# A change to a kernel

A Trainium2 kernel in raw Bass. Each change is traced through the code before it is run; then its result is given, and at the end why.

## The inputs

The reference program's inputs, by name, type and shape:

~~~text
L0_attn_z: float32 [4, 1024, 256]
L0_attn_ln_scale: float32 [256]
L0_attn_ln_bias: float32 [256]
L0_attn_w_qkv: float32 [256, 768]
L0_attn_w_proj: float32 [256, 256]
L0_attn_b_proj: float32 [256]
L0_ffn_index_b: int32 [512]
L0_ffn_index_t: int32 [512]
L0_ffn_sw1: float32 [128, 256]
L0_ffn_sb1: float32 [128]
L0_ffn_sw2: float32 [128, 256]
L0_ffn_sb2: float32 [128]
L0_ffn_sw3: float32 [256, 128]
L0_ffn_sb3: float32 [256]
L0_ffn_s_ln_g: float32 [128]
L0_ffn_s_ln_b: float32 [128]
L0_ffn_sg_w: float32 [1, 256]
L0_ffn_sg_b: float32 [1]
L0_ffn_eg_w: float32 [8, 256]
L0_ffn_eg_b: float32 [8]
L0_ffn_exp_bias: float32 [8]
L0_ffn_ew1: float32 [8, 128, 256]
L0_ffn_eb1: float32 [8, 128]
L0_ffn_ew2: float32 [8, 128, 256]
L0_ffn_eb2: float32 [8, 128]
L0_ffn_ew3: float32 [8, 256, 128]
L0_ffn_eb3: float32 [8, 256]
L0_ffn_sel_ln_g: float32 [128]
L0_ffn_sel_ln_b: float32 [128]
~~~

## The kernel

This version passes the check below. Parts that the changes do not touch are left out, as marked.

~~~python
from contextlib import ExitStack
import concourse.bass as bass
from concourse import mybir
P = 128
B, N, D = 4, 1024, 256
H, HD = 16, 16
E, F = 8, 128
M = 512
NT = N // P
KD = D // P
EPS = 1e-5
GH = 4
G = H // GH
HALF = 512
NH = N // HALF
HU = G * NH
QT = HALF // P
NPART = 6
KR = NPART * HD
KM = KR + 2
VW = 32
STEPS = HU * NT
LEAD = 12
SLOTS = STEPS + LEAD + 3
K_PARTS = [0, 1, 2, 0, 1, 0]
Q_PARTS = [0, 0, 0, 1, 1, 2]
MT = M // P
def attention_ring_order():
    order = []
    for slot in range(SLOTS):
        if slot < STEPS:
            order += [("max", slot, j) for j in range(4)]
        if slot % 8 == 1 and 0 <= slot // 8 - 1 < HU:
            order.append(("mt", slot // 8 - 1))
        e = slot - LEAD
        if e >= 0 and e % 8 == 2 and 0 <= e // 8 - 1 < HU:
            order.append(("ot", e // 8 - 1))
    return order
ATT = attention_ring_order()
R_V = 0
R_ATT = R_V + NT // 2
R_PROJ = R_ATT + len(ATT)
R_FFN = R_PROJ + NT // 2
R_BATCH = R_FFN + NT
S_ZT = 0
S_QK = S_ZT + KD
S_ATT = S_QK + 2 * KD
S_AT = S_ATT + 2 * STEPS
S_XT = S_AT + KD
S_UT = S_XT + KD
S_BATCH = S_UT + 1
def build(nc, x, ln_params, w_q, w_k, w_v, w_proj, b_proj, index_b, index_t, sw12, sb12, sw3, sb3,
          hidden_ln, gate_w, gate_b, exp_bias, ew12, ebias12, ew3, eb3, out):
    f32, bf16, i32, u32 = mybir.dt.float32, mybir.dt.bfloat16, mybir.dt.int32, mybir.dt.uint32
    ALU, ACT, AX = mybir.AluOpType, mybir.ActivationFunctionType, mybir.AxisListType
    x1_dram = nc.dram_tensor("x1_scratch", [B * N, D], f32, kind="Internal").ap()
# ... lines 57 to 60 left out
    with ExitStack() as ctx:
        def sb(name, shape, dt=f32):
            return ctx.enter_context(nc.sbuf_tensor(name, shape, dt))
        def sem(name):
            return ctx.enter_context(nc.semaphore(name))
# ... lines 66 to 69 left out
        x1 = sb("x1", [P, NT, D])
        hid = sb("hid", [P, NT, D])
        anat = sb("anat", [P, NT, D])
        act = anat[:, :, 0:F]
        qkf = sb("qkf", [P, 2, N])
        resid = sb("resid", [P, N])
        parts = sb("parts", [P, 2, 3, N], bf16)
        qp = sb("qp", [P, NH, H, HALF], bf16)
        kp = sb("kp", [P, H, N], bf16)
        vaug = sb("vaug", [P, NT, H, VW])
        prob = sb("prob", [P, 2, GH, HALF])
        oT = sb("oT", [P, 2, HALF])
        wq = sb("wq", [P, KD, D])
        wk = sb("wk", [P, KD, D])
        wv = sb("wv", [P, KD, D])
        wp = sb("wp", [P, KD, D])
        w12 = sb("w12", [P, KD, 2 * F])
        w3 = sb("w3", [P, D])
        wg = sb("wg", [P, KD, 1 + E])
        bproj = sb("bproj", [P, D])
        b12 = sb("b12", [P, 2 * F])
        b3 = sb("b3", [P, D])
        bgate = sb("bgate", [P, 1 + E])
        bexp = sb("bexp", [P, E])
        eb12 = sb("eb12", [E, 2 * F])
        ebo = sb("ebo", [E, D])
        lnp = sb("lnp", [P, 2, KD])
        hln = sb("hln", [P, 4])
        epsc = sb("epsc", [P, 1])
        ident = sb("ident", [P, P])
        pick = sb("pick", [E, E, P])
        iota = sb("iota", [P, E])
        iotai = sb("iotai", [P, E], i32)
        mx = sb("mx", [P, 2, GH * QT * 2])
        nm = sb("nm", [P, 2, GH * QT])
        mp = sb("mp", [GH * QT, 2, 2, P], bf16)
        rsum = sb("rsum", [P, QT * GH])
        st6 = sb("st6", [P, NT, 6])
        LN = ["z", "y", "x", "u", "f"]
        mv = {k: sb("mv_" + k, [P, NT, 2]) for k in LN}
        lv = {k: sb("lv_" + k, [P, NT]) for k in LN}
        rstd = {k: sb("rstd_" + k, [P, NT]) for k in LN}
        lv2, rstd2, rr, vn = (sb(n, [P, NT]) for n in ("lv2", "rstd2", "rr", "vn"))
        r12, shift = (sb(n, [P, NT]) for n in ("r12", "shift"))
        idx_in = sb("idx_in", [P, 2, MT], i32)
        idxf = sb("idxf", [P, 2, MT])
        idxn = sb("idxn", [P, 2, MT])
        idx = sb("idx", [P, MT], i32)
        gate = sb("gate", [P, MT, 1 + E])
        gexp = sb("gexp", [P, MT, 1 + E])
        gsel = sb("gsel", [P, MT, E])
        top8 = sb("top8", [P, MT, 8])
        topi = sb("topi", [P, MT, 8], u32)
        topf = sb("topf", [P, MT])
        onehot = sb("onehot", [P, MT, E])
        ohs = sb("ohs", [P, MT, E])
        sc2 = sb("sc2", [P, MT, 2])
        ex2 = sb("ex2", [P, MT, 2])
        sum2 = sb("sum2", [P, MT])
        wt2 = sb("wt2", [P, MT, 2])
        ohT = qkf[0:E, 0, 0:M]
        bc = prob[:, :, :, :].rearrange("p a g n -> p (a g) n")
        xm = qp[:, :, :, :].rearrange("p a h n -> p (a h n)").bitcast(f32)\
            .rearrange("p (k e m) -> p k e m", k=KD, e=E)
        kflat = kp[:, :, :].rearrange("p h n -> p (h n)").bitcast(f32)
        we12 = kflat[:, 0:KD * E * 2 * F].rearrange("p (k e f) -> p k e f", k=KD, e=E)
        we3 = kflat[:, KD * E * 2 * F:KD * E * 2 * F + E * D].rearrange("p (e d) -> p e d", e=E)
        zm = xm[:, 0, :, :]
        mout = resid[:, 0:D]
        sbuf2 = [ctx.enter_context(nc.psum_tensor(f"sc{i}", [P, 2 * HALF], f32)) for i in range(2)]
        ring = [ctx.enter_context(nc.psum_tensor(f"ring{i}", [P, HALF], f32)) for i in range(3)]
        obank = ctx.enter_context(nc.psum_tensor("obank", [P, HALF], f32))
        s_const = sem("constants_loaded")
        s_made = sem("constants_made")
        s_iota = sem("iota_made")
        s_vset = sem("value_operand_preset")
        s_xin = sem("x_loaded")
        s_full = sem("score_buffer_filled")
        s_free = sem("score_buffer_taken")
        r_full = sem("ring_filled")
        r_free = sem("ring_taken")
        s_stats = {k: sem("stats_" + k) for k in LN}
        s_mean = {k: sem("mean_" + k) for k in LN}
        s_log = {k: sem("log_" + k) for k in LN}
        s_rstd = {k: sem("rstd_of_" + k) for k in LN}
        s_norm = {k: sem("normalized_" + k) for k in LN}
        s_small = sem("small_vector_steps")
        s_vn = sem("variance_of_z")
        s_log2 = sem("log_of_variance_of_z")
        s_rstd2 = sem("second_rstd_of_z")
        s_shift = sem("shift_of_z")
        s_zs = sem("z_scaled")
        s_zb = sem("z_with_bias")
        s_zT = sem("transposed")
        s_first = sem("first_part")
        s_resid = sem("residual_of_first_part")
        s_second = sem("second_part")
        s_third = sem("third_part")
        s_pack = [sem("parts_stacked_even"), sem("parts_stacked_odd")]
        s_hmax = sem("half_unit_maxima")
        s_nm = sem("negated_maxima")
        s_m1 = sem("maxima_first_part")
        s_mrow = [sem("maxima_rows_even"), sem("maxima_rows_odd")]
        s_exp = sem("exponentials_ready")
        s_av = sem("value_product_step")
        s_oT = sem("output_evacuated")
        s_rs = sem("reciprocal_sums")
        s_x1 = sem("x1_ready")
        s_he = sem("hidden_exp")
        s_hc = sem("hidden_chain")
        s_res = sem("result_ready")
        s_x1st = sem("x1_stored")
        s_out = sem("out_stored")
        s_idx = sem("index_steps")
        s_idxin = sem("indices_loaded")
        s_we = sem("expert_weights_loaded")
        s_xg = sem("routed_rows_gathered")
        s_g = sem("gate_steps")
        s_ge = sem("gate_exponentials")
        s_bc = sem("one_hot_spread")
        s_xm = sem("masked_by_expert")
        s_mix = sem("mix_steps")
        s_held = sem("waits_held")
        s_scat = sem("routed_rows_stored")
        block = ctx.enter_context(nc.Block())
        const_loads = [
            (wk[:, :, :], w_k.rearrange("(k p) n -> p k n", p=P)),
            (wq[:, :, :], w_q.rearrange("(k p) n -> p k n", p=P)),
            (lnp[:, :, :], ln_params),
            (bproj[:, :], b_proj.partition_broadcast(P)),
            (wv[:, :, :], w_v.rearrange("(k p) n -> p k n", p=P)),
            (wp[:, :, :], w_proj.rearrange("(k p) n -> p k n", p=P)),
            (w12[:, :, :], sw12.rearrange("(k p) n -> p k n", p=P)),
            (w3[:, :], sw3),
            (wg[:, :, :], gate_w.rearrange("(k p) n -> p k n", p=P)),
            (b12[:, :], sb12.partition_broadcast(P)),
# ... lines 206 to 212 left out
        C_ALL = 16 * len(const_loads)
        @block.sync
        def _(sp):
            sp.dma_start(idx_in[:, 0, :], index_b.rearrange("(p c) -> p c", p=P)).then_inc(s_idxin, 16)
            sp.dma_start(idx_in[:, 1, :], index_t.rearrange("(p c) -> p c", p=P)).then_inc(s_idxin, 16)
            for dst, src in const_loads:
                sp.dma_start(dst, src).then_inc(s_const, 16)
            with sp.Fori(0, B) as b:
                sp.dma_start(x_sb[:, :, :], x_tiles[b, :, :, :]).then_inc(s_xin, 16)
                for c in range(2 * KD):
                    sp.wait_ge(s_third, 2 * KD * b + c + 1)
                    mt = c % KD
                    for r in range(NPART):
                        rows = slice(r * HD, (r + 1) * HD)
                        if c < KD:
                            sp.dma_start(kp[rows, mt * 8:mt * 8 + 8, :], parts[:, c % 2, K_PARTS[r], :])\
                              .then_inc(s_pack[c % 2], 16)
                        else:
                            for h in range(NH):
                                sp.dma_start(qp[rows, h, mt * 8:mt * 8 + 8, :],
                                             parts[:, c % 2, Q_PARTS[r], h * HALF:(h + 1) * HALF])\
                                  .then_inc(s_pack[c % 2], 16)
                for u in range(HU):
                    g, qh = u // NH, u % NH
                    sp.wait_ge(r_free, R_BATCH * b + R_ATT + ATT.index(("mt", u)) + 1)
                    for j in range(2):
                        sp.dma_start(qp[KR + j:KR + j + 1, qh, g * GH:(g + 1) * GH, :],
                                     mp[:, u % 2, j, :]).then_inc(s_mrow[u % 2], 16)
                sp.wait_ge(s_x1, b + 1)
                sp.dma_start(x1_tiles[b, :, :, :], x1[:, :, :]).then_inc(s_x1st, 16)
                sp.wait_ge(s_res, b + 1)
                sp.dma_start(out_tiles[b, :, :, :], hid[:, :, :]).then_inc(s_out, 16)
                sp.wait_ge(s_x1st, 16 * (b + 1))
                sp.wait_ge(s_out, 16 * (b + 1))
                sp.sem_inc(s_held, 1)
            sp.wait_ge(s_av, STEPS * B)
            sp.dma_start(we12, ew12.rearrange("(k p) e f -> p k e f", p=P)).then_inc(s_we, 16)
            sp.dma_start(we3, ew3).then_inc(s_we, 16)
            sp.wait_ge(s_scat, 16 * MT)
        @block.gpsimd
        def _(pool):
            nc.gpsimd.memset(ident[:, :], 0.0)
            nc.gpsimd.memset(pick[:, :, :], 0.0)
            nc.gpsimd.memset(epsc[:, :], EPS)
            nc.gpsimd.iota(iotai[:, :], pattern=[[1, E]], base=0, channel_multiplier=0).then_inc(s_iota, 1)
            pool.wait_ge(s_iota, 1)
            nc.gpsimd.affine_select(out=ident[:, :], in_=ident[:, :], compare_op=ALU.not_equal, fill=1.0,
                                    base=0, pattern=[[-1, P]], channel_multiplier=1)
            nc.gpsimd.affine_select(out=pick[:, :, :], in_=pick[:, :, :], compare_op=ALU.not_equal, fill=1.0,
                                    base=0, pattern=[[-1, E], [0, P]], channel_multiplier=1)\
                .then_inc(s_made, 1)
            pool.wait_ge(s_made, 1)
            nc.gpsimd.memset(kp[KR:KM, :, :], 1.0).then_inc(s_made, 1)
            pool.wait_ge(s_const, C_ALL)
            with pool.Fori(0, B) as b:
                pool.wait_ge(s_shift, b + 1)
                pool.sem_inc(s_held, 1)
                for t in range(NT):
                    ins = nc.gpsimd.tensor_scalar(zb[:, t, :], x_sb[:, t, :], rstd["z"][:, t:t + 1],
                                                  shift[:, t:t + 1], ALU.mult, ALU.add)
                ins.then_inc(s_zs, 1)
                pool.wait_ge(s_zs, b + 1)
                nc.gpsimd.tensor_tensor(zb[:, :, :], zb[:, :, :],
                                        bproj[:, :].rearrange("p (o d) -> p o d", o=1).to_broadcast([P, NT, D]),
                                        ALU.add).then_inc(s_zb, 1)
                for c in range(2 * KD):
                    pool.wait_ge(s_resid, 2 * KD * b + c + 1)
                    pool.sem_inc(s_held, 1)
                    nc.gpsimd.tensor_scalar(parts[:, c % 2, 1, :], resid[:, :], 1.0, 0.0, ALU.mult, ALU.add)\
                        .then_inc(s_second, 1)
                    pool.wait_ge(s_second, 2 * KD * b + c + 1)
                    nc.gpsimd.tensor_tensor(parts[:, c % 2, 2, :], resid[:, :], parts[:, c % 2, 1, :],
                                            ALU.subtract).then_inc(s_third, 1)
            pool.wait_ge(s_x1st, 16 * B)
            pool.wait_ge(s_res, B)
            pool.wait_ge(s_idx, 7)
            for c in range(MT):
                nc.gpsimd.indirect_dma_start(x1[:, c, :], None, x1_dram,
                                             bass.IndirectOffsetOnAxis(ap=idx[:, c:c + 1].bitcast(u32), axis=0))\
                    .then_inc(s_xg, 16)
            pool.wait_ge(s_out, 16 * B)
            pool.wait_ge(s_res, B + 1)
            for c in range(MT):
                nc.gpsimd.indirect_dma_start(out_rows,
                                             bass.IndirectOffsetOnAxis(ap=idx[:, c:c + 1].bitcast(u32), axis=0),
                                             hid[:, c, :], None).then_inc(s_scat, 16)
            pool.wait_ge(s_scat, 16 * MT)
        @block.scalar
        def _(sc):
            def rsqrt(src, log, dst, sem_log, sem_out, n):
                nc.scalar.activation(log, src, ACT.Ln, bias=epsc[:, 0:1]).then_inc(sem_log, 1)
                sc.wait_ge(sem_log, n + 1)
                nc.scalar.activation(dst, log, ACT.Exp, scale=-0.5).then_inc(sem_out, 1)
            def rstd_of(k, n, T):
                sc.wait_ge(s_mean[k], n + 1)
                rsqrt(mv[k][:, 0:T, 1], lv[k][:, 0:T], rstd[k][:, 0:T], s_log[k], s_rstd[k], n)
            def take(base, i):
                sc.wait_ge(s_full, base + i + 1)
                return sbuf2[i % 2]
            def evac_T(base, i, kk, width, scale=1.0, bias=0.0):
                src = take(base, i)
                nc.scalar.activation(zT[:, kk, 0:width], src[:, 0:width], ACT.Identity, scale=scale, bias=bias)\
                    .then_inc(s_free, 1)
            def ffn(base, rbase, i, n, T):
                rstd_of("x", n, T)
                for kk in range(KD):
                    evac_T(base, i + kk, kk, T * P)
                sc.wait_ge(r_free, rbase + R_FFN + NT // 2)
                nc.scalar.activation(act[:, 0:T, :], hid[:, 0:T, 0:F], ACT.Exp, scale=-1.0).then_inc(s_he, 1)
                rstd_of("u", n, T)
                evac_T(base, i + KD, 0, T * P, scale=hln[:, 0:1], bias=hln[:, 1:2])
            sc.wait_ge(s_made, 2)
            sc.wait_ge(s_const, C_ALL)
            with sc.Fori(0, B) as b:
                SB = S_BATCH * b
                rstd_of("z", b, NT)
                sc.wait_ge(s_vn, b + 1)
                rsqrt(vn[:, :], lv2[:, :], rstd2[:, :], s_log2, s_rstd2, b)
                for kk in range(KD):
                    evac_T(SB, S_ZT + kk, kk, N, scale=lnp[:, 0, kk:kk + 1], bias=lnp[:, 1, kk:kk + 1])
                for c in range(2 * KD):
                    src = take(SB, S_QK + c)
                    if c >= 2:
                        sc.wait_ge(s_resid, 2 * KD * b + c - 1)
                        sc.wait_ge(s_pack[c % 2], 16 * 18 * b + 16 * 6)
                    nc.scalar.activation(qkf[:, c % 2, :], src[:, :], ACT.Copy)
                    nc.scalar.activation(parts[:, c % 2, 0, :], src[:, :], ACT.Copy).then_inc(s_free, 1)
                for e in range(STEPS):
                    for a in range(2):
                        src = take(SB, S_ATT + 2 * e + a)
                        if e >= 2 and a == 0:
                            sc.wait_ge(s_av, STEPS * b + e - 1)
                        nc.scalar.activation(prob[:, e % 2, 2 * a:2 * a + 2, :].rearrange("p g n -> p (g n)"),
                                             src[:, :], ACT.Exp, scale=0.25).then_inc(s_free, 1)
                    if e % 8 == 0 and e > 0:
                        u = e // 8 - 1
                        sc.wait_ge(s_av, STEPS * b + 8 * u + 8)
                        nc.scalar.activation(oT[:, u % 2, :], obank[:, :], ACT.Copy).then_inc(s_oT, 1)
                sc.wait_ge(s_av, STEPS * (b + 1))
                nc.scalar.activation(oT[:, (HU - 1) % 2, :], obank[:, :], ACT.Copy).then_inc(s_oT, 1)
                for kk in range(KD):
                    evac_T(SB, S_AT + kk, kk, N)
                rstd_of("y", b, NT)
                ffn(SB, R_BATCH * b, S_XT, b, NT)
                rstd_of("f", b, NT)
            SB = S_BATCH * B
            rstd_of("x", B, MT)
            for kk in range(KD):
                evac_T(SB, kk, kk, M)
            sc.wait_ge(r_free, R_BATCH * B + 1)
            nc.scalar.activation(gexp[:, :, :], gate[:, :, :], ACT.Exp, scale=-1.0).then_inc(s_ge, 1)
            sc.wait_ge(s_g, 8)
            nc.scalar.activation(ex2[:, :, :], sc2[:, :, :], ACT.Exp).then_inc(s_ge, 1)
            for a in range(E // 2):
                src = take(SB, KD + a)
                nc.scalar.activation(bc[:, 2 * a:2 * a + 2, :].rearrange("p e m -> p (e m)"), src[:, :], ACT.Copy)\
                    .then_inc(s_free, 1)
            sc.wait_ge(r_free, R_BATCH * B + 3)
            nc.scalar.activation(act[:, 0:MT, :], hid[:, 0:MT, 0:F], ACT.Exp, scale=-1.0).then_inc(s_he, 1)
            rstd_of("u", B, MT)
            evac_T(SB, KD + E // 2, 0, M, scale=hln[:, 0:1], bias=hln[:, 1:2])
            sc.wait_ge(r_free, R_BATCH * B + 6)
            nc.scalar.activation(act[:, MT:2 * MT, :], hid[:, MT:2 * MT, 0:F], ACT.Exp, scale=-1.0)\
                .then_inc(s_he, 1)
            sc.wait_ge(s_mean["u"], B + 2)
            rsqrt(mv["u"][:, MT:2 * MT, 1], lv["u"][:, MT:2 * MT], rstd["u"][:, MT:2 * MT],
                  s_log["u"], s_rstd["u"], B + 1)
            evac_T(SB, KD + E // 2 + 1, 1, M, scale=hln[:, 2:3], bias=hln[:, 3:4])
            rstd_of("f", B, MT)
        @block.tensor
        def _(pe):
            def open_s(base, i):
                if i >= 2:
                    pe.wait_ge(s_free, base + i - 1)
                return sbuf2[i % 2]
            def open_r(base, i):
                if i >= 3:
                    pe.wait_ge(r_free, base + i - 2)
                return ring[i % 3]
            def transpose_in(base, i, src, T):
                dst = open_s(base, i)
                for t in range(T):
                    ins = nc.tensor.transpose(dst[:, t * P:(t + 1) * P], src[:, t, :], ident[:, :])
                ins.then_inc(s_full, 1)
            def project(base, i, t0, T, w, kd):
                dst = open_r(base, i)
                for t in range(t0, t0 + 2):
                    for k in range(kd):
                        ins = nc.tensor.matmul(dst[:, (t - t0) * D:(t - t0 + 1) * D], zT[:, k, t * P:(t + 1) * P],
                                               w[:, k, :], start=(k == 0), stop=(k == kd - 1))
                ins.then_inc(r_full, 1)
            pe.wait_ge(s_made, 1)
            pe.wait_ge(s_const, C_ALL)
            pe.wait_ge(s_vset, 1)
            w3k = w3[:, :].rearrange("p (o d) -> p o d", o=1)
            with pe.Fori(0, B) as b:
                SB, RB = S_BATCH * b, R_BATCH * b
# ... lines 410 to 423 left out
                for i in range(NT // 2):
                    project(RB, R_V + i, 2 * i, NT, wv, KD)
                pe.wait_ge(s_made, 2)
                pe.wait_ge(s_pack[0], 16 * 18 * (b + 1))
                pe.wait_ge(s_pack[1], 16 * 18 * (b + 1))
                pe.wait_ge(r_free, RB + R_ATT)
                r = R_ATT
                for slot in range(SLOTS):
                    e = slot - LEAD
                    def max_products(js):
                        nonlocal r
                        u = slot // 8
                        g, qh = u // NH, u % NH
                        for j in js:
                            n = (slot % 8) * 4 + j
                            h, qt, kh = g * GH + n // (2 * QT), (n // 2) % QT, n % 2
                            dst = open_r(RB, r)
                            nc.tensor.matmul(dst[:, :], qp[0:KR, qh, h, qt * P:(qt + 1) * P],
                                             kp[0:KR, h, kh * HALF:(kh + 1) * HALF],
                                             start=True, stop=True).then_inc(r_full, 1)
                            r += 1
                    def scores(a):
                        u, kt = e // 8, e % 8
                        g, qh = u // NH, u % NH
                        dst = open_s(SB, S_ATT + 2 * e + a)
                        if kt == 0 and a == 0:
                            pe.wait_ge(s_mrow[u % 2], 32 * (HU // 2 * b + u // 2 + 1))
                        for j in range(2):
                            h = g * GH + 2 * a + j
                            ins = nc.tensor.matmul(dst[:, j * HALF:(j + 1) * HALF],
                                                   kp[0:KM, h, kt * P:(kt + 1) * P], qp[0:KM, qh, h, :],
                                                   start=True, stop=True)
                        ins.then_inc(s_full, 1)
                    def value_product(v):
                        u, kt = v // 8, v % 8
                        g = u // NH
                        if kt == 0 and u > 0:
                            pe.wait_ge(s_oT, HU * b + u)
                        pe.wait_ge(s_free, SB + S_ATT + 2 * v + 2)
                        for i in range(GH):
                            ins = nc.tensor.matmul(obank[i * VW:(i + 1) * VW, :], vaug[:, kt, g * GH + i, :],
                                                   prob[:, v % 2, i, :], start=(kt == 0), stop=(kt == NT - 1))
                        ins.then_inc(s_av, 1)
# ... lines 467 to 504 left out
                pe.wait_ge(s_norm["u"], b + 1)
                transpose_in(SB, S_UT, act, NT)
                pe.wait_ge(s_free, SB + S_UT + 1)
                for i in range(NT // 2):
                    project(RB, R_FFN + NT // 2 + i, 2 * i, NT, w3k, 1)
            SB, RB = S_BATCH * B, R_BATCH * B
# ... lines 511 to 520 left out
            for i in range(MT // 2):
                project(RB, 1 + i, 2 * i, MT, w12, KD)
            pe.wait_ge(s_g, 6)
            dst = open_r(RB, 3)
            for c in range(MT):
# ... lines 526 to 534 left out
            pe.wait_ge(s_norm["u"], B + 1)
            transpose_in(SB, KD + E // 2, act, MT)
            pe.wait_ge(s_we, 32)
            pe.wait_ge(s_xm, 1)
# ... lines 539 to 552 left out
            pe.wait_ge(s_norm["u"], B + 2)
            transpose_in(SB, KD + E // 2 + 1, act[:, MT:2 * MT, :], MT)
            pe.wait_ge(s_xm, 2)
            for i in range(MT // 2):
# ... lines 557 to 563 left out
                ins.then_inc(r_full, 1)
        @block.vector
        def _(ve):
            def take(base, i):
                ve.wait_ge(r_full, base + i + 1)
                return ring[i % 3]
            def stats(k, src, n, t0, T, width):
                for t in range(t0, t0 + T):
                    ins = nc.vector.bn_stats(st6[:, t, :], src[:, t, 0:width])
                ins.then_inc(s_stats[k], 1)
                ve.wait_ge(s_stats[k], n + 1)
                ve.sem_inc(s_held, 1)
                for t in range(t0, t0 + T):
                    ins = nc.vector.bn_aggr(mv[k][:, t, :], st6[:, t, :])
                ins.then_inc(s_mean[k], 1)
            def normalize(k, dst, src, scale, t0, T, width):
                for t in range(t0, t0 + T):
                    ins = nc.vector.tensor_scalar(dst[:, t, 0:width], src[:, t, 0:width], mv[k][:, t, 0:1],
                                                  scale[:, t:t + 1], ALU.subtract, ALU.mult)
                ins.then_inc(s_norm[k], 1)
            def add_bias(base, i, t, dst, bias):
                src = take(base, i)
                return nc.vector.tensor_tensor(dst[:, t:t + 2, :], src[:, :].rearrange("p (t d) -> p t d", t=2),
                                               bias[:, :].rearrange("p (o d) -> p o d", o=1)
                                               .to_broadcast([P, 2, D]), ALU.add).then_inc(r_free, 1)
            def gated(n, h, t0, T):
                a = act[:, t0:t0 + T, :]
                for step, f in enumerate((
                        lambda: nc.vector.tensor_scalar(a, a, 1.0, None, ALU.add),
                        lambda: nc.vector.reciprocal(a, a),
                        lambda: nc.vector.tensor_tensor(a, a, h[:, t0:t0 + T, 0:F], ALU.mult),
                        lambda: nc.vector.tensor_tensor(a, a, h[:, t0:t0 + T, F:2 * F], ALU.mult))):
                    f().then_inc(s_hc, 1)
                    ve.wait_ge(s_hc, 4 * n + step + 1)
            def finish(n, T):
                stats("f", hid, n, 0, T, D)
                ve.wait_ge(s_rstd["f"], n + 1)
                normalize("f", hid, hid, rstd["f"], 0, T, D)
                ve.wait_ge(s_norm["f"], n + 1)
                nc.vector.tensor_tensor(hid[:, 0:T, :], hid[:, 0:T, :], x1[:, 0:T, :], ALU.add)\
                    .then_inc(s_res, 1)
            nc.vector.memset(vaug[:, :, :, :], 0.0).then_inc(s_small, 1)
            ve.wait_ge(s_small, 1)
            nc.vector.memset(vaug[:, :, :, HD:HD + 1], 1.0).then_inc(s_vset, 1)
            ve.wait_ge(s_idxin, 32)
            nc.vector.tensor_copy(idxf[:, :, :], idx_in[:, :, :]).then_inc(s_idx, 1)
            ve.wait_ge(s_idx, 1)
            nc.vector.tensor_scalar(idxn[:, 0, :], idxf[:, 0, :], 0.0, float(B), ALU.is_lt, ALU.mult)
            nc.vector.tensor_scalar(idxn[:, 1, :], idxf[:, 1, :], 0.0, float(N), ALU.is_lt, ALU.mult)\
                .then_inc(s_idx, 1)
            ve.wait_ge(s_idx, 2)
            nc.vector.tensor_tensor(idxf[:, :, :], idxf[:, :, :], idxn[:, :, :], ALU.add).then_inc(s_idx, 1)
            ve.wait_ge(s_idx, 3)
            nc.vector.tensor_scalar(idxn[:, 0, :], idxf[:, 0, :], float(N), None, ALU.mult).then_inc(s_idx, 1)
            ve.wait_ge(s_idx, 4)
            nc.vector.tensor_tensor(idxn[:, 1, :], idxn[:, 0, :], idxf[:, 1, :], ALU.add).then_inc(s_idx, 1)
            ve.wait_ge(s_idx, 5)
            nc.vector.tensor_copy(idx[:, :], idxn[:, 1, :]).then_inc(s_idx, 1)
            ve.wait_ge(s_iota, 1)
            nc.vector.tensor_copy(iota[:, :], iotai[:, :]).then_inc(s_idx, 1)
            ve.wait_ge(s_const, C_ALL)
            with ve.Fori(0, B) as b:
                RB = R_BATCH * b
                ve.wait_ge(s_xin, 16 * (b + 1))
                stats("z", x_sb, b, 0, NT, D)
                ve.wait_ge(s_rstd["z"], b + 1)
                nc.vector.tensor_tensor(rr[:, :], rstd["z"][:, :], rstd["z"][:, :], ALU.mult).then_inc(s_small, 1)
                nc.vector.scalar_tensor_tensor(shift[:, :], mv["z"][:, :, 0], -1.0, rstd["z"][:, :],
                                               ALU.mult, ALU.mult).then_inc(s_shift, 1)
                ve.wait_ge(s_small, 2 * b + 2)
                nc.vector.tensor_tensor(vn[:, :], rr[:, :], mv["z"][:, :, 1], ALU.mult).then_inc(s_vn, 1)
                ve.wait_ge(s_rstd2, b + 1)
                nc.vector.tensor_tensor(r12[:, :], rstd["z"][:, :], rstd2[:, :], ALU.mult).then_inc(s_small, 1)
                ve.wait_ge(s_small, 2 * b + 3)
                normalize("z", zn, x_sb, r12, 0, NT, D)
# ... lines 639 to 644 left out
                for i in range(NT // 2):
# ... lines 646 to 648 left out
                    ins.then_inc(r_free, 1)
                for i, item in enumerate(ATT):
                    src = take(RB, R_ATT + i)
                    if item[0] == "max":
# ... lines 653 to 667 left out
                    else:
# ... lines 669 to 671 left out
                        ve.wait_ge(r_free, RB + R_ATT + i)
                        nc.vector.reciprocal(rsum[:, :], o[:, :, HD]).then_inc(s_rs, 1)
                        ve.wait_ge(s_rs, HU * b + u + 1)
                        o4 = src[:, :].rearrange("p (q h n) -> p q h n", h=GH, n=VW)
                        r4 = rsum[:, :].rearrange("p (q h o) -> p q h o", h=GH, o=1)\
                            .to_broadcast([P, QT, GH, HD])
                        a4 = anat[:, qh * QT:(qh + 1) * QT, g * GH * HD:(g + 1) * GH * HD]\
                            .rearrange("p q (h d) -> p q h d", h=GH)
                        nc.vector.tensor_tensor(a4, o4[:, :, :, 0:HD], r4, ALU.mult).then_inc(r_free, 1)
                ve.wait_ge(s_zb, b + 1)
                for i in range(NT // 2):
                    src = take(RB, R_PROJ + i)
                    nc.vector.tensor_tensor(x1[:, 2 * i:2 * i + 2, :], src[:, :].rearrange("p (t d) -> p t d", t=2),
                                            zb[:, 2 * i:2 * i + 2, :], ALU.add).then_inc(r_free, 1)
                ve.wait_ge(r_free, RB + R_PROJ + NT // 2)
                stats("y", x1, b, 0, NT, D)
                ve.wait_ge(s_rstd["y"], b + 1)
                normalize("y", x1, x1, rstd["y"], 0, NT, D)
                ve.wait_ge(s_norm["y"], b + 1)
                nc.vector.tensor_tensor(x1[:, :, :], x1[:, :, :], x_sb[:, :, :], ALU.add).then_inc(s_x1, 1)
                ve.wait_ge(s_x1, b + 1)
                stats("x", x1, b, 0, NT, D)
                ve.wait_ge(s_rstd["x"], b + 1)
                normalize("x", zn, x1, rstd["x"], 0, NT, D)
                for i in range(NT // 2):
                    add_bias(RB, R_FFN + i, 2 * i, hid, b12)
                ve.wait_ge(s_he, b + 1)
                gated(b, hid, 0, NT)
                stats("u", act, b, 0, NT, F)
                ve.wait_ge(s_rstd["u"], b + 1)
                normalize("u", act, act, rstd["u"], 0, NT, F)
                for i in range(NT // 2):
                    add_bias(RB, R_FFN + NT // 2 + i, 2 * i, hid, b3)
                ve.wait_ge(r_free, RB + R_BATCH)
                finish(b, NT)
            RB = R_BATCH * B
            ve.wait_ge(s_xg, 16 * MT)
            stats("x", x1, B, 0, MT, D)
            ve.wait_ge(s_rstd["x"], B + 1)
            normalize("x", zn, x1, rstd["x"], 0, MT, D)
            src = take(RB, 0)
            nc.vector.tensor_tensor(gate[:, :, :], src[:, 0:16 * MT].rearrange("p (c n) -> p c n", n=16)[:, :, 0:1 + E],
                                    bgate[:, :].rearrange("p (o n) -> p o n", o=1).to_broadcast([P, MT, 1 + E]),
                                    ALU.add).then_inc(r_free, 1)
            ve.wait_ge(s_out, 16 * B)
            for i in range(MT // 2):
                add_bias(RB, 1 + i, 2 * i, hid, b12)
            ve.wait_ge(s_ge, 1)
            nc.vector.tensor_scalar(gexp[:, :, :], gexp[:, :, :], 1.0, None, ALU.add).then_inc(s_g, 1)
            ve.wait_ge(s_g, 1)
            nc.vector.reciprocal(gate[:, :, :], gexp[:, :, :]).then_inc(s_g, 1)
            ve.wait_ge(s_g, 2)
            nc.vector.tensor_tensor(gsel[:, :, :], gate[:, :, 1:1 + E],
                                    bexp[:, :].rearrange("p (o n) -> p o n", o=1).to_broadcast([P, MT, E]),
                                    ALU.add).then_inc(s_g, 1)
            ve.wait_ge(s_g, 3)
            for c in range(MT):
                ins = nc.vector.max(top8[:, c, :], gsel[:, c, :])
            ins.then_inc(s_g, 1)
            ve.wait_ge(s_g, 4)
            for c in range(MT):
                ins = nc.vector.max_index(topi[:, c, :], top8[:, c, :], gsel[:, c, :])
            ins.then_inc(s_mix, 1)
            ve.wait_ge(s_mix, 1)
            nc.vector.tensor_copy(topf[:, :], topi[:, :, 0]).then_inc(s_g, 1)
            ve.wait_ge(s_g, 5)
            for c in range(MT):
                ins = nc.vector.tensor_scalar(onehot[:, c, :], iota[:, :], topf[:, c:c + 1], None, ALU.is_equal)
            ins.then_inc(s_g, 1)
            ve.wait_ge(s_g, 6)
            nc.vector.tensor_tensor(ohs[:, :, :], onehot[:, :, :], gate[:, :, 1:1 + E], ALU.mult).then_inc(s_g, 1)
            ve.wait_ge(s_g, 7)
            nc.vector.tensor_copy(sc2[:, :, 0], gate[:, :, 0])
            nc.vector.tensor_reduce(sc2[:, :, 1], ohs[:, :, :], AX.X, ALU.add).then_inc(s_g, 1)
            src = take(RB, 3)
            nc.vector.tensor_copy(ohT, src[0:E, 0:M]).then_inc(r_free, 1)
            ve.wait_ge(s_ge, 2)
            nc.vector.tensor_reduce(sum2[:, :], ex2[:, :, :], AX.X, ALU.add).then_inc(s_mix, 1)
            ve.wait_ge(s_mix, 2)
            nc.vector.reciprocal(sum2[:, :], sum2[:, :]).then_inc(s_mix, 1)
            ve.wait_ge(s_mix, 3)
            nc.vector.tensor_tensor(wt2[:, :, :], ex2[:, :, :],
                                    sum2[:, :].rearrange("p (c o) -> p c o", o=1).to_broadcast([P, MT, 2]),
                                    ALU.mult).then_inc(s_mix, 1)
            ve.wait_ge(s_free, S_BATCH * B + KD + E // 2)
            for k in range(KD):
                for e in range(E):
                    ins = nc.vector.tensor_tensor(xm[:, k, e, :], zT[:, k, 0:M], bc[:, e, :], ALU.mult)
            ins.then_inc(s_xm, 1)
            ve.wait_ge(s_he, B + 1)
            gated(B, hid, 0, MT)
            stats("u", act, B, 0, MT, F)
            ve.wait_ge(s_rstd["u"], B + 1)
            normalize("u", act, act, rstd["u"], 0, MT, F)
            for i in range(MT // 2):
                src = take(RB, 4 + i)
                nc.vector.tensor_copy(hid[:, MT + 2 * i:MT + 2 * i + 2, :],
                                      src[:, :].rearrange("p (t d) -> p t d", t=2)).then_inc(r_free, 1)
            for i in range(MT // 2):
                add_bias(RB, 6 + i, 2 * i, hid, b3)
            ve.wait_ge(s_he, B + 2)
            gated(B + 1, hid, MT, MT)
            stats("u", act, B + 1, MT, MT, F)
            ve.wait_ge(s_rstd["u"], B + 2)
            normalize("u", act, act, rstd["u"], MT, MT, F)
            ve.wait_ge(s_free, S_BATCH * B + KD + E // 2 + 2)
            for e in range(E):
                ins = nc.vector.tensor_tensor(zm[:, e, :], zT[:, 1, 0:M], bc[:, e, :], ALU.mult)
            ins.then_inc(s_xm, 1)
            for c in range(MT):
                src = take(RB, 8 + c // 2)
                ve.wait_ge(s_mix, 4 + 2 * c)
                ins = nc.vector.tensor_scalar(mout, src[:, (c % 2) * D:(c % 2 + 1) * D], wt2[:, c, 1:2], None,
                                              ALU.mult).then_inc(s_mix, 1)
                ve.wait_ge(s_mix, 5 + 2 * c)
                nc.vector.scalar_tensor_tensor(hid[:, c, :], hid[:, c, :], wt2[:, c, 0:1], mout,
                                               ALU.mult, ALU.add).then_inc(s_mix, 1)
            ve.wait_ge(s_mix, 4 + 2 * MT)
            finish(B, MT)
def kernel(L0_attn_z, L0_attn_ln_scale, L0_attn_ln_bias, L0_attn_w_qkv, L0_attn_w_proj, L0_attn_b_proj,
# ... lines 792 to 798 left out
    w_qkv = np.asarray(L0_attn_w_qkv).reshape(D, H, HD, 3)
    def tiles_of_8_heads(w):
        return w.reshape(D, 2, 8, HD).transpose(0, 1, 3, 2).reshape(D, D)
    sw1, sw2, ew1, ew2, ew3 = (np.asarray(a) for a in (L0_ffn_sw1, L0_ffn_sw2, L0_ffn_ew1, L0_ffn_ew2, L0_ffn_ew3))
# ... lines 803 to 822 left out
    args = [nc.dram_tensor(k, a.shape, mybir.dt.from_np(a.dtype), kind="ExternalInput").ap()
            for k, a in arrays.items()]
    args.append(nc.dram_tensor("out", (B, N, D), mybir.dt.float32, kind="ExternalOutput").ap())
# ... lines 826 to 829 left out
~~~

## The check

Each version is built for the chip and then run in the instruction-level simulator with its race detector on. The run must end, and the outputs must be finite and agree with the reference within bounds. A version can fail by a data race, a semaphore race, a deadlock, NaN or inf, wrong values, a read of memory that it has not written, or a refusal by the build. The simulator fills memory that was never written with NaN and refuses most reads of bytes that still belong to an earlier tile.

## Change 1, to the kernel above

~~~diff
--- before.py
+++ after.py
@@ -95,7 +95,7 @@
         ebo = sb("ebo", [E, D])
         lnp = sb("lnp", [P, 2, KD])
         hln = sb("hln", [P, 4])
-        epsc = sb("epsc", [P, 1])
+        mhalf = sb("mhalf", [P, NT])
         ident = sb("ident", [P, P])
         pick = sb("pick", [E, E, P])
         iota = sb("iota", [P, E])
@@ -150,12 +150,12 @@
         r_free = sem("ring_taken")
         s_stats = {k: sem("stats_" + k) for k in LN}
         s_mean = {k: sem("mean_" + k) for k in LN}
-        s_log = {k: sem("log_" + k) for k in LN}
+        s_log = {k: sem("variance_plus_eps_" + k) for k in LN}
         s_rstd = {k: sem("rstd_of_" + k) for k in LN}
         s_norm = {k: sem("normalized_" + k) for k in LN}
         s_small = sem("small_vector_steps")
         s_vn = sem("variance_of_z")
-        s_log2 = sem("log_of_variance_of_z")
+        s_log2 = sem("variance_of_z_plus_eps")
         s_rstd2 = sem("second_rstd_of_z")
         s_shift = sem("shift_of_z")
         s_zs = sem("z_scaled")
@@ -175,7 +175,7 @@
         s_oT = sem("output_evacuated")
         s_rs = sem("reciprocal_sums")
         s_x1 = sem("x1_ready")
-        s_he = sem("hidden_exp")
+        s_he = sem("hidden_tanh")
         s_hc = sem("hidden_chain")
         s_res = sem("result_ready")
         s_x1st = sem("x1_stored")
@@ -253,7 +253,7 @@
         def _(pool):
             nc.gpsimd.memset(ident[:, :], 0.0)
             nc.gpsimd.memset(pick[:, :, :], 0.0)
-            nc.gpsimd.memset(epsc[:, :], EPS)
+            nc.gpsimd.memset(mhalf[:, :], -0.5)
             nc.gpsimd.iota(iotai[:, :], pattern=[[1, E]], base=0, channel_multiplier=0).then_inc(s_iota, 1)
             pool.wait_ge(s_iota, 1)
             nc.gpsimd.affine_select(out=ident[:, :], in_=ident[:, :], compare_op=ALU.not_equal, fill=1.0,
@@ -264,7 +264,19 @@
             pool.wait_ge(s_made, 1)
             nc.gpsimd.memset(kp[KR:KM, :, :], 1.0).then_inc(s_made, 1)
             pool.wait_ge(s_const, C_ALL)
+            pool.wait_ge(s_made, 2)
+            def power(src, var, dst, sem_var, sem_out, n):
+                pool.sem_inc(s_held, 1)
+                nc.gpsimd.tensor_scalar(var, src, 1.0, EPS, ALU.mult, ALU.add).then_inc(sem_var, 1)
+                pool.wait_ge(sem_var, n + 1)
+                nc.gpsimd.tensor_tensor(dst, var, mhalf[:, 0:dst.shape[1]], ALU.pow).then_inc(sem_out, 1)
+            def rstd_of(k, n, t0, T):
+                pool.wait_ge(s_mean[k], n + 1)
+                power(mv[k][:, t0:t0 + T, 1], lv[k][:, t0:t0 + T], rstd[k][:, t0:t0 + T], s_log[k], s_rstd[k], n)
             with pool.Fori(0, B) as b:
+                rstd_of("z", b, 0, NT)
+                pool.wait_ge(s_vn, b + 1)
+                power(vn[:, :], lv2[:, :], rstd2[:, :], s_log2, s_rstd2, b)
                 pool.wait_ge(s_shift, b + 1)
                 pool.sem_inc(s_held, 1)
                 for t in range(NT):
@@ -283,6 +295,8 @@
                     pool.wait_ge(s_second, 2 * KD * b + c + 1)
                     nc.gpsimd.tensor_tensor(parts[:, c % 2, 2, :], resid[:, :], parts[:, c % 2, 1, :],
                                             ALU.subtract).then_inc(s_third, 1)
+                for k in ("y", "x", "u", "f"):
+                    rstd_of(k, b, 0, NT)
             pool.wait_ge(s_x1st, 16 * B)
             pool.wait_ge(s_res, B)
             pool.wait_ge(s_idx, 7)
@@ -290,6 +304,10 @@
                 nc.gpsimd.indirect_dma_start(x1[:, c, :], None, x1_dram,
                                              bass.IndirectOffsetOnAxis(ap=idx[:, c:c + 1].bitcast(u32), axis=0))\
                     .then_inc(s_xg, 16)
+            rstd_of("x", B, 0, MT)
+            rstd_of("u", B, 0, MT)
+            rstd_of("u", B + 1, MT, MT)
+            rstd_of("f", B, 0, MT)
             pool.wait_ge(s_out, 16 * B)
             pool.wait_ge(s_res, B + 1)
             for c in range(MT):
@@ -299,13 +317,6 @@
             pool.wait_ge(s_scat, 16 * MT)
         @block.scalar
         def _(sc):
-            def rsqrt(src, log, dst, sem_log, sem_out, n):
-                nc.scalar.activation(log, src, ACT.Ln, bias=epsc[:, 0:1]).then_inc(sem_log, 1)
-                sc.wait_ge(sem_log, n + 1)
-                nc.scalar.activation(dst, log, ACT.Exp, scale=-0.5).then_inc(sem_out, 1)
-            def rstd_of(k, n, T):
-                sc.wait_ge(s_mean[k], n + 1)
-                rsqrt(mv[k][:, 0:T, 1], lv[k][:, 0:T], rstd[k][:, 0:T], s_log[k], s_rstd[k], n)
             def take(base, i):
                 sc.wait_ge(s_full, base + i + 1)
                 return sbuf2[i % 2]
@@ -314,20 +325,15 @@
                 nc.scalar.activation(zT[:, kk, 0:width], src[:, 0:width], ACT.Identity, scale=scale, bias=bias)\
                     .then_inc(s_free, 1)
             def ffn(base, rbase, i, n, T):
-                rstd_of("x", n, T)
                 for kk in range(KD):
                     evac_T(base, i + kk, kk, T * P)
                 sc.wait_ge(r_free, rbase + R_FFN + NT // 2)
-                nc.scalar.activation(act[:, 0:T, :], hid[:, 0:T, 0:F], ACT.Exp, scale=-1.0).then_inc(s_he, 1)
-                rstd_of("u", n, T)
+                nc.scalar.activation(act[:, 0:T, :], hid[:, 0:T, 0:F], ACT.Tanh, scale=0.5).then_inc(s_he, 1)
                 evac_T(base, i + KD, 0, T * P, scale=hln[:, 0:1], bias=hln[:, 1:2])
             sc.wait_ge(s_made, 2)
             sc.wait_ge(s_const, C_ALL)
             with sc.Fori(0, B) as b:
                 SB = S_BATCH * b
-                rstd_of("z", b, NT)
-                sc.wait_ge(s_vn, b + 1)
-                rsqrt(vn[:, :], lv2[:, :], rstd2[:, :], s_log2, s_rstd2, b)
                 for kk in range(KD):
                     evac_T(SB, S_ZT + kk, kk, N, scale=lnp[:, 0, kk:kk + 1], bias=lnp[:, 1, kk:kk + 1])
                 for c in range(2 * KD):
@@ -352,15 +358,12 @@
                 nc.scalar.activation(oT[:, (HU - 1) % 2, :], obank[:, :], ACT.Copy).then_inc(s_oT, 1)
                 for kk in range(KD):
                     evac_T(SB, S_AT + kk, kk, N)
-                rstd_of("y", b, NT)
                 ffn(SB, R_BATCH * b, S_XT, b, NT)
-                rstd_of("f", b, NT)
             SB = S_BATCH * B
-            rstd_of("x", B, MT)
             for kk in range(KD):
                 evac_T(SB, kk, kk, M)
             sc.wait_ge(r_free, R_BATCH * B + 1)
-            nc.scalar.activation(gexp[:, :, :], gate[:, :, :], ACT.Exp, scale=-1.0).then_inc(s_ge, 1)
+            nc.scalar.activation(gexp[:, :, :], gate[:, :, :], ACT.Tanh, scale=0.5).then_inc(s_ge, 1)
             sc.wait_ge(s_g, 8)
             nc.scalar.activation(ex2[:, :, :], sc2[:, :, :], ACT.Exp).then_inc(s_ge, 1)
             for a in range(E // 2):
@@ -368,17 +371,12 @@
                 nc.scalar.activation(bc[:, 2 * a:2 * a + 2, :].rearrange("p e m -> p (e m)"), src[:, :], ACT.Copy)\
                     .then_inc(s_free, 1)
             sc.wait_ge(r_free, R_BATCH * B + 3)
-            nc.scalar.activation(act[:, 0:MT, :], hid[:, 0:MT, 0:F], ACT.Exp, scale=-1.0).then_inc(s_he, 1)
-            rstd_of("u", B, MT)
+            nc.scalar.activation(act[:, 0:MT, :], hid[:, 0:MT, 0:F], ACT.Tanh, scale=0.5).then_inc(s_he, 1)
             evac_T(SB, KD + E // 2, 0, M, scale=hln[:, 0:1], bias=hln[:, 1:2])
             sc.wait_ge(r_free, R_BATCH * B + 6)
-            nc.scalar.activation(act[:, MT:2 * MT, :], hid[:, MT:2 * MT, 0:F], ACT.Exp, scale=-1.0)\
+            nc.scalar.activation(act[:, MT:2 * MT, :], hid[:, MT:2 * MT, 0:F], ACT.Tanh, scale=0.5)\
                 .then_inc(s_he, 1)
-            sc.wait_ge(s_mean["u"], B + 2)
-            rsqrt(mv["u"][:, MT:2 * MT, 1], lv["u"][:, MT:2 * MT], rstd["u"][:, MT:2 * MT],
-                  s_log["u"], s_rstd["u"], B + 1)
             evac_T(SB, KD + E // 2 + 1, 1, M, scale=hln[:, 2:3], bias=hln[:, 3:4])
-            rstd_of("f", B, MT)
         @block.tensor
         def _(pe):
             def open_s(base, i):
@@ -588,13 +586,12 @@
                                                .to_broadcast([P, 2, D]), ALU.add).then_inc(r_free, 1)
             def gated(n, h, t0, T):
                 a = act[:, t0:t0 + T, :]
-                for step, f in enumerate((
-                        lambda: nc.vector.tensor_scalar(a, a, 1.0, None, ALU.add),
-                        lambda: nc.vector.reciprocal(a, a),
-                        lambda: nc.vector.tensor_tensor(a, a, h[:, t0:t0 + T, 0:F], ALU.mult),
-                        lambda: nc.vector.tensor_tensor(a, a, h[:, t0:t0 + T, F:2 * F], ALU.mult))):
-                    f().then_inc(s_hc, 1)
-                    ve.wait_ge(s_hc, 4 * n + step + 1)
+                nc.vector.scalar_tensor_tensor(a, a, 1.0, h[:, t0:t0 + T, 0:F], ALU.add, ALU.mult)\
+                    .then_inc(s_hc, 1)
+                ve.wait_ge(s_hc, 2 * n + 1)
+                nc.vector.scalar_tensor_tensor(a, a, 0.5, h[:, t0:t0 + T, F:2 * F], ALU.mult, ALU.mult)\
+                    .then_inc(s_hc, 1)
+                ve.wait_ge(s_hc, 2 * n + 2)
             def finish(n, T):
                 stats("f", hid, n, 0, T, D)
                 ve.wait_ge(s_rstd["f"], n + 1)
@@ -717,9 +714,7 @@
             for i in range(MT // 2):
                 add_bias(RB, 1 + i, 2 * i, hid, b12)
             ve.wait_ge(s_ge, 1)
-            nc.vector.tensor_scalar(gexp[:, :, :], gexp[:, :, :], 1.0, None, ALU.add).then_inc(s_g, 1)
-            ve.wait_ge(s_g, 1)
-            nc.vector.reciprocal(gate[:, :, :], gexp[:, :, :]).then_inc(s_g, 1)
+            nc.vector.tensor_scalar(gate[:, :, :], gexp[:, :, :], 0.5, 0.5, ALU.mult, ALU.add).then_inc(s_g, 2)
             ve.wait_ge(s_g, 2)
             nc.vector.tensor_tensor(gsel[:, :, :], gate[:, :, 1:1 + E],
                                     bexp[:, :].rearrange("p (o n) -> p o n", o=1).to_broadcast([P, MT, E]),
~~~

### Trace

**Step 1. The hunks in order.**
- `epsc` [P,1] becomes `mhalf` [P,NT]: 4 to 32 bytes per partition.
- Semaphore labels change; the number of semaphores does not.
- The Pool memset fills `mhalf` with -0.5.
- Pool gains `wait_ge(s_made, 2)`, `power` and `rstd_of`, with calls for z and vn at the loop head, y/x/u/f at its end, and x/u/u/f in the tail. They touch `mv`, `lv`, `rstd`, `lv2`, `rstd2`, `s_log`, `s_rstd`, `s_held`.
- ACT loses `rsqrt`, all `rstd_of` calls, and their waits on `s_mean`, `s_vn` and `s_log`.
- `Exp(scale=-1)` becomes `Tanh(scale=0.5)` into `act` and `gexp`.
- `gated` goes from four steps to two; `s_hc` waits become 2n+1 and 2n+2.
- The gate sigmoid becomes one `tensor_scalar` with `then_inc(s_g, 2)`.

**Step 2. Who fills `mhalf`, and is it ready?** Pool's memset precedes `iota`, whose completion Pool waits on. Pool then waits `s_made` 1 and 2. Each Q7 core fills and later reads its own 16 partitions. The shapes are `mhalf[:, 0:8]` for T=8 and `mhalf[:, 0:4]` in the tail, matching `dst`. All eight columns are written. No printed line still names `epsc`.

**Step 3. Is the arithmetic the same?** `var*1.0 + EPS`, then power -0.5, equals exp(-0.5·ln(var+EPS)). The base is positive because a variance is at least 0 up to rounding and EPS is added. All operands are fp32 in SBUF, so Pool's lack of PSUM access is not touched. Whether Pool's `tensor_tensor` takes `ALU.pow` is something the Trainium skill does not say; it stays as an open legality risk.

**Step 4. Pool's own read-after-write.** `lv` is written with `then_inc(sem_var, 1)` and the next line waits n+1. For z, b=0 waits 1, b=2 waits 3, b=3 waits 4. For u the tail uses n=4 then n=5, waiting 5 and 6. `rstd["z"]` is then a pointer scalar of Pool's zb `tensor_scalar`, with no direct wait on `s_rstd["z"]`. Is that read ordered? Vector waits `s_rstd["z"] >= b+1` before issuing `shift`, and Pool waits `s_shift >= b+1` before zb. The completion passes through Vector, so this closes.

**Step 5. Can Pool and Vector block each other?** In batch 0, Vector does stats z, then waits `s_rstd["z"]` 1. Pool waits only `s_mean["z"]` 1 and supplies it. Vector issues rr, shift and vn; Pool waits `s_vn` 1 and gives `s_rstd2` 1; Vector computes r12. Pool then does zb and the four c trips, then y, x, u, f, exactly the order of Vector's stats. ACT does not have to be ahead for y: Vector reaches y after the projection, long after `s_third` 4. Batch 2 repeats with waits of 3. Before the tail, Pool finishes f of batch 3, which Vector needs for `s_res` 4; only then does Pool wait `s_res` B. It issues four gathers before x at n=4, and Vector waits `s_xg` 64 before its stats x. Tail order x, u, u, f is the same on both sides. No cycle appears.

**Step 6. Reuse of the statistics tiles.** Pool writes `rstd["z"]` for b+1 after `s_mean["z"]` b+2 in count. Vector reaches that increment only after its reads of batch b and many of its own waits. Pool's earlier read ended before `wait_ge(s_zs, b+1)`. Vector overwrites `vn` next batch only after it passed `s_rstd2`, which follows Pool's read of `vn`. The `mv[k]` reads end before `s_rstd[k]`, which Vector awaits.

**Step 7. ACT lost its waits: does `zT` lose an order?** For the x transposes, `take` waits on `s_full`; PE queues them after the attention projection, and the skill page on TensorE says matmuls complete in program order. For u, PE waits `s_norm["u"]` before `transpose_in(SB, S_UT, ...)`, so the FFN projection has read `zT`. In the tail, `evac_T(SB, KD + E // 2, 0, M)` overwrites `zT[:,0]`, which Vector read for xm. Formerly `s_mean["u"]` covered it. Now PE waits `s_norm["u"] >= 5` before that transpose, and Vector increments it after the xm loop on its FIFO queue. The second evacuation of `zT[:,1]` sits behind `s_norm["u"] >= 6`. Both still hold. The z transposes' own wait lies in the omitted lines 410 to 423.

**Step 8. `qkf` and `parts` for c = 0, 1 of the next batch.** ACT has no `s_resid` wait there. It takes S_QK only once PE has produced it, and PE earlier waited `s_pack[0]` and `s_pack[1]` at 288·(b+1) in batch b. Those DMAs follow `s_third`, which follows Pool's use of `resid`, which follows Vector's read of `qkf`. Both buffers are safe by this chain, without the removed waits.

**Step 9. `act`.** ACT's Tanh waits `r_free` at R_FFN+4, so `hid` is complete. It overwrites `anat[:, :, 0:F]` after having taken S_AT, so PE's reads of `anat` ended. In the tail the first half waits R+3 and the second R+6, when the expert copies into `hid[:, 4:8]` have freed ring slots 4 and 5. The previous S_UT transpose was taken by ACT itself.

**Step 10. `gated`.** (tanh(h/2)+1)·h·0.5·h2 equals silu(h)·h2. The counts are n=0: 1, 2; n=2: 5, 6; n=5: 11, 12; two increments per call. Each in-place step is waited for before `stats` reads `act`. The operands are SBUF tensors of [P,T,128] on all partitions.

**Step 11. Gate count.** The new line gives `s_g` 2, then gsel 3, max 4, topf 5, onehot 6, ohs 7, reduce 8. PE's 6 and ACT's 8 mean the same points. `gate` is overwritten after `s_ge` 1, so ACT's read ended. Is an increment of 2 allowed? The Trainium skill overview gives 1 for compute semaphores. The semaphore is a counter and no wait uses 1, so the value is sound; whether the builder refuses it is a remaining risk.

**Step 12. Space and `s_held`.** Growth is 28 bytes. `s_held` gets more increments from Pool, and no printed line waits on it.

**Step 13. Weighing.** No race, lost count or cycle is found on printed lines. The riskiest new access is Pool's read of `rstd["z"]` after its own write, closed by `pool.wait_ge(s_shift, b + 1)`. The remaining doubt is a build refusal over `ALU.pow` on Pool or the increment of 2. A pass is forecast.

Verdict before the run: it passes the check (chance of passing: 80 in 100).

### Result

The version passed the check.

## Why change 1 passed

A near version failed with a data race:

~~~text
RaceCondition: Serialization hazard (Pool instruction with Q7 core 0 writing SBUF partitions 96-111 then Pool instruction with Q7 core 6 writing SBUF partitions 96-111): the earlier instruction is Pool instruction #12 and engine Pool is only synchronized with Pool instructions through #11 when the current instruction issues; two Q7 cores both reading, or both writing, the same 16 SBUF partitions at the same time can corrupt data and hang the Pool engine (seen on trn2 hardware). Make the Pool engine wait for the earlier instruction's completion before it issues the current one.
Earlier instruction:
[cut]
~~~

From that version to this one:

~~~diff
--- before.py
+++ after.py
@@ -265,4 +265,5 @@
             nc.gpsimd.memset(kp[KR:KM, :, :], 1.0).then_inc(s_made, 1)
             pool.wait_ge(s_const, C_ALL)
+            pool.wait_ge(s_made, 2)
             def power(src, var, dst, sem_var, sem_out, n):
                 pool.sem_inc(s_held, 1)
~~~

The riskiest spot is the first `power` call on Pool. Just before it, Pool issues `nc.gpsimd.memset(kp[KR:KM, :, :], 1.0)`. With KR = 6·16 = 96, that operand starts at partition 96, so Q7 core 0 writes the group 96-111 (the memset itself covers 96 and 97). The next Pool compute instruction is `tensor_scalar(var, src, ...)` on `lv["z"]`, which starts at partition 0, so core 6 writes 96-111.

The message supplies the rule: two Q7 cores both writing the same 16 partitions need a completion wait between them, even though `kp` and `lv` are different bytes. `pool.wait_ge(s_made, 2)` waits for the memset's own increment. The near version lacks only that line and fails with core 0 then core 6 on 96-111. Instruction #12 is likely the memset, since its text is cut.

`pool.wait_ge(s_mean["z"], ...)` cannot replace it, because nothing that Vector waits for before its first `s_mean["z"]` increment follows the memset, directly or through another engine. In the kernel before the change, Pool's next compute instruction stood behind `s_shift`. That came from Vector after `s_rstd["z"]`, which ACT gave only after `sc.wait_ge(s_made, 2)`. Moving the rstd work to Pool cut that chain.

The trace in hindsight. The pass was called, but the real hazard was never examined. Step 2 records that Pool waits for `s_made` 2, yet only for the readiness of `mhalf`; it misses the memset that starts at partition 96. Step 13 instead names the read of `rstd["z"]` as riskiest.

Step 5 is false in "ACT does not have to be ahead for y": the y statistics need the projection, which reads `zT` after ACT's `evac_T(SB, S_AT + kk, kk, N)`. There is still no cycle.

Steps 7 and 8 rest partly on left-out lines: PE's order around the x transposes, and Vector's read of `qkf`. The result settles the doubts of steps 3 and 11 for this build and simulator: `ALU.pow` on Pool and the increment of 2 were accepted. On the chip: not run.

To carry over. When compute work moves onto Pool, compare the start partitions of neighbouring Pool instructions and check for a wait on the earlier one's completion wherever two different Q7 cores would write the same 16 partitions, even in unrelated tensors.
